# A change to a kernel

A Trainium2 kernel in raw Bass. Each change is traced through the code before it is run; then its result is given, and at the end why.

## The inputs

The reference program's inputs, by name, type and shape:

~~~text
dense_ctx: float32 [2048, 16]
ids: int32 [2048, 32]
tbl_0: float32 [12500, 64]
tbl_1: float32 [1000, 64]
tbl_2: float32 [12500, 64]
tbl_3: float32 [1250, 64]
tbl_4: float32 [1250, 64]
tbl_5: float32 [12500, 64]
tbl_6: float32 [12500, 64]
tbl_7: float32 [12500, 64]
tbl_8: float32 [1250, 64]
tbl_9: float32 [1000, 64]
tbl_10: float32 [12500, 64]
tbl_11: float32 [12500, 64]
tbl_12: float32 [1000, 64]
tbl_13: float32 [1250, 64]
tbl_14: float32 [125000, 64]
tbl_15: float32 [12500, 64]
tbl_16: float32 [12500, 64]
tbl_17: float32 [1250, 64]
tbl_18: float32 [12500, 64]
tbl_19: float32 [1250, 64]
tbl_20: float32 [1000, 64]
tbl_21: float32 [125000, 64]
tbl_22: float32 [1000, 64]
tbl_23: float32 [12500, 64]
tbl_24: float32 [1250, 64]
tbl_25: float32 [1000, 64]
tbl_26: float32 [12500, 64]
tbl_27: float32 [1000, 64]
tbl_28: float32 [1250, 64]
tbl_29: float32 [12500, 64]
tbl_30: float32 [12500, 64]
tbl_31: float32 [12500, 64]
W_top1: float32 [272, 512]
b_top1: float32 [512]
W_top2: float32 [512, 256]
b_top2: float32 [256]
W_top3: float32 [256, 1]
L0_rec_kernel: float32 [64, 496, 64]
L0_rec_W: float32 [256, 496]
L0_rec_b: float32 [256]
~~~

## The kernel

This version passes the check below.

~~~python
from contextlib import ExitStack
import concourse.bass as bass
from concourse import mybir
NUM_FIELDS = 32
EMB = 64
BATCH = 2048
DENSE = 16
D1 = 256
H1 = 512
H2 = 256
P = 128
COLS = 512
DOUBLES = NUM_FIELDS // 2
CHUNK_TILES = (1, 1, 2, 4, 4, 4)
CHUNKS = [(sum(CHUNK_TILES[:i]), tiles) for i, tiles in enumerate(CHUNK_TILES)]
NCHUNKS = len(CHUNKS)
assert sum(CHUNK_TILES) * P == BATCH
SLOTS = []
for _m in range(1, DOUBLES):
    SLOTS += [(_m, _j) for _j in range(_m)]
    if _m % 4 == 3:
        SLOTS += [(_m - 2, None), (_m, None)]
NSLOTS = len(SLOTS)
FIRST_SLOT = {m: SLOTS.index((m, 0)) for m in range(1, DOUBLES)}
SLOT_BLOCK = []
BLOCKS = []
for _m, _j in SLOTS:
    SLOT_BLOCK.append(len(BLOCKS))
    BLOCKS += [(_m, None, 0)] if _j is None else [(_m, _j, 0), (_m, _j, 1)]
NBLOCKS = len(BLOCKS)
NQUADS = NBLOCKS // 4
assert NBLOCKS == 248
GROUP_QUADS = 16
NGROUPS = -(-NQUADS // GROUP_QUADS)
PHASE = 4
NPHASES = NSLOTS // PHASE
RING = 3
PROD_BLOCKS = 16
PROD_QUADS = PROD_BLOCKS // 4
TURNS_AHEAD = 4
SPARE_AT = 2 * (NQUADS - (NGROUPS - 1) * GROUP_QUADS)
SPARE = 32 - SPARE_AT
assert 4 * SPARE == DENSE
LAYER_TERMS = [NGROUPS] * 4 + [4] * 2 + [2]
NOUTS = len(LAYER_TERMS)
H1_OUTS, H2_OUTS = 4, 6
FIRST_LAYER_PHASE = 2
K_PIECES = [(1, 3), (4, 5), (6, 7), (8, 9), (10, 11), (12, 13), (14, 14), (15, 15)]
def row_slots(m):
    return [s for s, (row, j) in enumerate(SLOTS) if row == m and j is not None]
def piece_range(piece):
    first, last = K_PIECES[piece]
    start = FIRST_SLOT[first]
    end = FIRST_SLOT[last + 1] if last + 1 < DOUBLES else NSLOTS
    return start, end
def piece_of(s):
    return next(n for n in range(len(K_PIECES)) if piece_range(n)[0] <= s < piece_range(n)[1])
def last_slot_of_double(j):
    return max(s for s, (m, p) in enumerate(SLOTS) if j in (m, p) or (p is None and j == m - 1))
LAST_SLOT = [last_slot_of_double(j) for j in range(DOUBLES)]
def pair_index(r, c):
    return r * NUM_FIELDS - r * (r + 1) // 2 + c - r - 1
def block_pairs(n):
    m, j, half = BLOCKS[n]
    if j is None:
        return (2 * m, 2 * m + 1), (2 * m - 2, 2 * m - 1)
    return (2 * j, 2 * m + half), (2 * j + 1, 2 * m + half)
def sum_rows():
    rows = [0] * (NGROUPS * P)
    for n in range(NBLOCKS):
        quad = n // 4
        at = quad // GROUP_QUADS * P + n % 4 * 32 + 2 * (quad % GROUP_QUADS)
        rows[at:at + 2] = [pair_index(*pair) for pair in block_pairs(n)]
    return rows
def quads_done(phase):
    if phase < 0:
        return 0
    if phase >= NPHASES - 1:
        return NQUADS
    return SLOT_BLOCK[(phase + 1) * PHASE] // 4
def program():
    steps = [("fold", 0, 0)]
    steps += [("turn", 0, j) for j in range(TURNS_AHEAD)]
    for i in range(NCHUNKS):
        for phase in range(NPHASES):
            steps += [("slot", i, s) for s in range(phase * PHASE, (phase + 1) * PHASE)]
            if i == 0:
                turned = [j for j in range(TURNS_AHEAD, DOUBLES) if FIRST_SLOT[j] // PHASE - 1 == phase]
            else:
                turned = [TURNS_AHEAD + phase] if TURNS_AHEAD + phase < DOUBLES else []
            steps += [("turn", i, j) for j in turned]
            if i + 1 < NCHUNKS and phase >= NPHASES - TURNS_AHEAD:
                steps.append(("turn", i + 1, phase - NPHASES + TURNS_AHEAD))
            if phase == 0 and i > 0:
                steps += [("sum", i - 1, q) for q in range(quads_done(NPHASES - 2), NQUADS)]
            steps += [("sum", i, q) for q in range(quads_done(phase - 2), quads_done(phase - 1))]
            if i > 0 and 0 <= phase - FIRST_LAYER_PHASE < NOUTS:
                steps.append(("layer", i - 1, phase - FIRST_LAYER_PHASE))
    steps += [("sum", NCHUNKS - 1, q) for q in range(quads_done(NPHASES - 2), NQUADS)]
    steps += [("layer", NCHUNKS - 1, k) for k in range(NOUTS)]
    return steps
PROGRAM = program()
SHARED = [step for step in PROGRAM if step[0] in ("turn", "layer")]
SHARED_USE = {step: n for n, step in enumerate(SHARED)}
def turns_before(n):
    return sum(step[0] == "turn" for step in SHARED[:n])
def layers_before(n):
    return sum(step[0] == "layer" for step in SHARED[:n])
TURN_USE = {step[1:]: n for n, step in enumerate(step for step in SHARED if step[0] == "turn")}
def wait(engine, semaphore, count):
    if count > 0:
        engine.wait_ge(semaphore, count)
def build(nc, tables, ids, dense_t, k_slots, w_cols, l0_b, w_top1, b_top1, w_top2, b_top2, w_top3, out):
    fp32 = mybir.dt.float32
    i32 = mybir.dt.int32
    u32 = mybir.dt.uint32
    ALU = mybir.AluOpType
    ACT = mybir.ActivationFunctionType
    with ExitStack() as ctx:
        def sb(name, shape, dt=fp32):
            return ctx.enter_context(nc.sbuf_tensor(name, shape, dt))
        def psum(name, shape):
            return ctx.enter_context(nc.psum_tensor(name, shape, fp32))
        def sem(name):
            return ctx.enter_context(nc.semaphore(name))
        k_sb = sb("k_sb", [P, NSLOTS, P])
        emb = sb("emb", [P, DOUBLES, 4, 2, EMB])
        emb_t = sb("emb_t", [P, DOUBLES, COLS])
        prod = sb("prod", [P, PROD_BLOCKS, COLS])
        ids_sb = sb("ids_sb", [P, BATCH // P, NUM_FIELDS], i32)
        ident = sb("ident", [P, P])
        pair_sel = sb("pair_sel", [P, 62])
        w_comb_sb = sb("w_comb_sb", [P, NGROUPS, H1])
        b_comb_sb = sb("b_comb_sb", [P, H1 // P])
        w2_sb = sb("w2_sb", [P, H1 // P, H2])
        w3_sb = sb("w3_sb", [P, H2 // P])
        l0_b_sb = sb("l0_b_sb", [P, D1 // P])
        b1_sb = sb("b1_sb", [P, H1 // P])
        b2_sb = sb("b2_sb", [P, H2 // P])
        sums_sb = sb("sums_sb", [P, NGROUPS, COLS])
        h1_sb = sb("h1_sb", [P, H1 // P, COLS])
        h2_sb = sb("h2_sb", [P, H2 // P, COLS])
        y_sb = sb("y_sb", [1, BATCH])
        w_cols_sb, w1_sb = h1_sb[:, 0:D1 // P, :], h1_sb[:, D1 // P:, :]
        bilinear = psum("bilinear", [P, 2 * RING, COLS])
        sums = psum("sums", [P, COLS])
        shared = psum("shared", [P, COLS])
        s_ids = [sem(f"s_ids{n}") for n in range(2)]
        s_k = [sem(f"s_k{n}") for n in range(len(K_PIECES))]
        s_factors = sem("s_factors")
        s_weights = sem("s_weights")
        s_consts = sem("s_consts")
        s_ident = sem("s_ident")
        s_folded = sem("s_folded")
        s_folded_out = sem("s_folded_out")
        s_gathered = [sem(f"s_gathered{j}") for j in range(DOUBLES)]
        s_turned = sem("s_turned")
        s_emb_t = sem("s_emb_t")
        s_bilinear = sem("s_bilinear")
        s_prod = sem("s_prod")
        s_summed = sem("s_summed")
        s_sums_out = sem("s_sums_out")
        s_dense = sem("s_dense")
        s_layer = sem("s_layer")
        s_layer_out = sem("s_layer_out")
        s_stored = sem("s_stored")
        def cols(i):
            return CHUNKS[i][1] * P
        def gathered_count(i):
            return 32 * (CHUNKS[i][0] + CHUNKS[i][1])
        block = ctx.enter_context(nc.Block())
        @block.sync
        def _(sp):
            ids_by_tile = ids.rearrange("(t p) f -> p t f", p=P)
            sp.dma_start(ids_sb[:, 0:1, :], ids_by_tile[:, 0:1, :]).then_inc(s_ids[0], 16)
            for piece in range(len(K_PIECES)):
                start, end = piece_range(piece)
                sp.dma_start(k_sb[:, start:end, :], k_slots[:, start:end, :]).then_inc(s_k[piece], 16)
                if piece == 0:
                    sp.dma_start(ids_sb[:, 1:, :], ids_by_tile[:, 1:, :]).then_inc(s_ids[1], 16)
            for i in range(NCHUNKS):
                at = CHUNKS[i][0] * P
                sp.wait_ge(s_sums_out, (i + 1) * NGROUPS)
                for b in range(4):
                    sp.dma_start(sums_sb[32 * b + SPARE_AT:32 * (b + 1), NGROUPS - 1, 0:cols(i)],
                                 dense_t[b * SPARE:(b + 1) * SPARE, at:at + cols(i)]).then_inc(s_dense, 16)
            sp.wait_ge(s_layer_out, NCHUNKS * NOUTS)
            sp.dma_start(out, y_sb[:]).then_inc(s_stored, 16)
            sp.wait_ge(s_stored, 16)
        @block.gpsimd
        def _(pool):
            pool.wait_ge(s_ids[0], 16)
            for i, (start, tiles) in enumerate(CHUNKS):
                if i == 1:
                    pool.wait_ge(s_consts, 1)
                    pool.wait_ge(s_ids[1], 16)
                for j in range(DOUBLES):
                    if i > 0:
                        pool.wait_ge(s_turned, TURN_USE[i - 1, j] + 1)
                    for f in (2 * j, 2 * j + 1):
                        for t in range(tiles):
                            nc.gpsimd.indirect_dma_start(
                                emb[:, j, t, f % 2, :], None, tables[f],
                                bass.IndirectOffsetOnAxis(ap=ids_sb[:, start + t, f:f + 1].bitcast(u32), axis=0),
                            ).then_inc(s_gathered[j], 16)
                    if i == 0 and j == 0:
                        pool.wait_ge(s_consts, 1)
                        nc.gpsimd.affine_select(out=ident[:], in_=ident[:], compare_op=ALU.not_equal, fill=1.0,
                                                base=0, pattern=[[-1, P]], channel_multiplier=1).then_inc(s_ident, 1)
        @block.scalar
        def _(act):
            factors = (
                (w_cols_sb, w_cols.rearrange("(k p) n -> p k n", p=P)),
                (w1_sb, w_top1[0:D1, :].rearrange("(k p) n -> p k n", p=P)),
                (l0_b_sb[:], l0_b),
                (b1_sb[:], b_top1),
            )
            for dst, src in factors:
                act.dma_start(dst, src).then_inc(s_factors, 16)
            weights = [
                (w2_sb[:], w_top2.rearrange("(g p) n -> p g n", p=P)),
                (w3_sb[:], w_top3),
                (b2_sb[:], b_top2),
            ]
            for b in range(4):
                weights.append((w_comb_sb[32 * b + SPARE_AT:32 * (b + 1), NGROUPS - 1, :],
                                w_top1[D1 + b * SPARE:D1 + (b + 1) * SPARE, :]))
            for dst, src in weights:
                act.dma_start(dst, src).then_inc(s_weights, 16)
            def turn_out(i, j):
                act.wait_ge(s_turned, TURN_USE[i, j] + 1)
                if i > 0:
                    act.wait_ge(s_prod, (i - 1) * NSLOTS + LAST_SLOT[j] + 1)
                nc.scalar.activation(emb_t[:, j, 0:cols(i)], shared[:, 0:cols(i)], ACT.Copy).then_inc(s_emb_t, 1)
            def group_out(i, g):
                act.wait_ge(s_summed, i * NQUADS + min(GROUP_QUADS * (g + 1), NQUADS))
                wait(act, s_layer, (i - 1) * NOUTS + H1_OUTS)
                nc.scalar.activation(sums_sb[:, g, 0:cols(i)], sums[:, 0:cols(i)], ACT.Copy).then_inc(s_sums_out, 1)
            def layer_out(i, k):
                n = cols(i)
                act.wait_ge(s_layer, i * NOUTS + k + 1)
                if k < H1_OUTS:
                    nc.scalar.activation(h1_sb[:, k, 0:n], shared[:, 0:n], ACT.Relu,
                                         bias=b_comb_sb[:, k:k + 1]).then_inc(s_layer_out, 1)
                elif k < H2_OUTS:
                    m = k - H1_OUTS
                    nc.scalar.activation(h2_sb[:, m, 0:n], shared[:, 0:n], ACT.Relu,
                                         bias=b2_sb[:, m:m + 1]).then_inc(s_layer_out, 1)
                else:
                    at = CHUNKS[i][0] * P
                    nc.scalar.activation(y_sb[:, at:at + n], shared[0:1, 0:n], ACT.Copy).then_inc(s_layer_out, 1)
            for kind, i, which in PROGRAM:
                if kind == "turn":
                    turn_out(i, which)
                elif kind == "sum" and ((which + 1) % GROUP_QUADS == 0 or which == NQUADS - 1):
                    group_out(i, which // GROUP_QUADS)
                elif kind == "layer":
                    layer_out(i, which)
        @block.vector
        def _(dve):
            nc.vector.memset(ident[:], 0.0).then_inc(s_consts, 1)
            nc.vector.memset(pair_sel[:], 0.0).then_inc(s_consts, 1)
            dve.wait_ge(s_consts, 2)
            nc.vector.memset(pair_sel[0:EMB, 30:31], 1.0).then_inc(s_consts, 1)
            nc.vector.memset(pair_sel[EMB:P, 31:32], 1.0).then_inc(s_consts, 1)
            dve.wait_ge(s_factors, 16 * 4)
            dve.wait_ge(s_folded, 1)
            nc.vector.tensor_tensor(b_comb_sb[:], shared[:, 0:H1 // P], b1_sb[:], ALU.add).then_inc(s_folded_out, 1)
            for at, g in enumerate(reversed(range(NGROUPS))):
                dve.wait_ge(s_folded, at + 2)
                if g == NGROUPS - 1:
                    parts_out = [slice(32 * b, 32 * b + SPARE_AT) for b in range(4)]
                else:
                    parts_out = [slice(0, P)]
                for rows in parts_out:
                    last = nc.vector.tensor_copy(w_comb_sb[rows, g, :], bilinear[rows, g, :])
                last.then_inc(s_folded_out, 1)
            def multiply(i, s):
                m, j = SLOTS[s]
                n = cols(i)
                g = i * NSLOTS + s
                bank = 2 * (g % RING)
                quad = i * NQUADS + SLOT_BLOCK[s] // 4
                at = (i * NBLOCKS + SLOT_BLOCK[s]) % PROD_BLOCKS
                wait(dve, s_summed, quad - PROD_QUADS + 1)
                dve.wait_ge(s_bilinear, g + 1)
                if j is None:
                    nc.vector.tensor_tensor(prod[EMB:P, at, 0:n], bilinear[EMB:P, bank, 0:n],
                                            emb_t[EMB:P, m - 1, 0:n], ALU.mult)
                    last = nc.vector.tensor_tensor(prod[0:EMB, at, 0:n], bilinear[0:EMB, bank + 1, 0:n],
                                                   emb_t[0:EMB, m, 0:n], ALU.mult)
                else:
                    last = nc.vector.tensor_tensor(prod[:, at:at + 2, 0:n], bilinear[:, bank:bank + 2, 0:n],
                                                   emb_t[:, j:j + 1, 0:n].to_broadcast([P, 2, n]), ALU.mult)
                last.then_inc(s_prod, 1)
            for kind, i, which in PROGRAM:
                if kind == "slot":
                    multiply(i, which)
        @block.tensor
        def _(pe):
            def fold():
                pe.wait_ge(s_factors, 16 * 4)
                for m in range(H1 // P):
                    for k in range(D1 // P):
                        last = nc.tensor.matmul(shared[:, m:m + 1], w1_sb[:, k, m * P:(m + 1) * P],
                                                l0_b_sb[:, k:k + 1], start=k == 0, stop=k == D1 // P - 1)
                last.then_inc(s_folded, 1)
                for g in reversed(range(NGROUPS)):
                    for k in range(D1 // P):
                        last = nc.tensor.matmul(bilinear[:, g, :], w_cols_sb[:, k, g * P:(g + 1) * P], w1_sb[:, k, :],
                                                start=k == 0, stop=k == D1 // P - 1)
                    last.then_inc(s_folded, 1)
                pe.wait_ge(s_consts, 4)
                pe.wait_ge(s_ident, 1)
                pe.wait_ge(s_folded_out, 1 + NGROUPS)
            def shared_bank_free(use):
                wait(pe, s_emb_t, turns_before(use))
                wait(pe, s_layer_out, layers_before(use))
            def turn(i, j):
                shared_bank_free(SHARED_USE["turn", i, j])
                pe.wait_ge(s_gathered[j], gathered_count(i))
                for t in range(CHUNKS[i][1]):
                    last = nc.tensor.transpose(shared[:, t * P:(t + 1) * P], emb[:, j, t, :, :], ident[:])
                last.then_inc(s_turned, 1)
            def slot(i, s):
                m, j = SLOTS[s]
                n = cols(i)
                g = i * NSLOTS + s
                bank = 2 * (g % RING)
                if i == 0 and (s == 0 or piece_of(s) != piece_of(s - 1)):
                    pe.wait_ge(s_k[piece_of(s)], 16)
                if j == 0:
                    pe.wait_ge(s_emb_t, TURN_USE[i, m] + 1)
                wait(pe, s_prod, g - RING + 1)
                low = m if j is not None else m - 1
                nc.tensor.matmul(bilinear[:, bank, 0:n], k_sb[0:EMB, s, :], emb_t[0:EMB, low, 0:n],
                                 start=True, stop=True)
                nc.tensor.matmul(bilinear[:, bank + 1, 0:n], k_sb[EMB:P, s, :], emb_t[EMB:P, m, 0:n],
                                 start=True, stop=True).then_inc(s_bilinear, 1)
            def slot_of_block(n):
                return max(s for s in range(NSLOTS) if SLOT_BLOCK[s] <= n)
            def sum_quad(i, quad):
                n = cols(i)
                group, pos = divmod(quad, GROUP_QUADS)
                if pos == 0:
                    wait(pe, s_sums_out, i * NGROUPS + group)
                pe.wait_ge(s_prod, i * NSLOTS + slot_of_block(4 * quad + 3) + 1)
                at = (i * NBLOCKS + 4 * quad) % PROD_BLOCKS
                for b in range(4):
                    last = nc.tensor.matmul(sums[32 * b:32 * b + 32, 0:n], pair_sel[:, 30 - 2 * pos:62 - 2 * pos],
                                            prod[:, at + b, 0:n], start=pos == 0,
                                            stop=pos == GROUP_QUADS - 1 or quad == NQUADS - 1,
                                            tile_position=(0, 32 * b))
                last.then_inc(s_summed, 1)
            def layer(i, k):
                n = cols(i)
                if i == 0 and k == 0:
                    pe.wait_ge(s_weights, 16 * 7)
                shared_bank_free(SHARED_USE["layer", i, k])
                if k < H1_OUTS:
                    pe.wait_ge(s_sums_out, (i + 1) * NGROUPS)
                elif k < H2_OUTS:
                    pe.wait_ge(s_layer_out, i * NOUTS + H1_OUTS)
                else:
                    pe.wait_ge(s_layer_out, i * NOUTS + H2_OUTS)
                for term in range(LAYER_TERMS[k]):
                    if k < H1_OUTS:
                        if term == NGROUPS - 1:
                            pe.wait_ge(s_dense, (i + 1) * (16 * 4))
                        weights, x = w_comb_sb[:, term, k * P:(k + 1) * P], sums_sb[:, term, 0:n]
                    elif k < H2_OUTS:
                        weights, x = w2_sb[:, term, (k - H1_OUTS) * P:(k - H1_OUTS + 1) * P], h1_sb[:, term, 0:n]
                    else:
                        weights, x = w3_sb[:, term:term + 1], h2_sb[:, term, 0:n]
                    last = nc.tensor.matmul(shared[0:weights.shape[1], 0:n], weights, x,
                                            start=term == 0, stop=term == LAYER_TERMS[k] - 1)
                last.then_inc(s_layer, 1)
            for kind, i, which in PROGRAM:
                if kind == "fold":
                    fold()
                elif kind == "turn":
                    turn(i, which)
                elif kind == "slot":
                    slot(i, which)
                elif kind == "sum":
                    sum_quad(i, which)
                elif kind == "layer":
                    layer(i, which)
def kernel(**inputs):
    import numpy as np
    import concourse.bacc as bacc
    from concourse.bass_utils import run_bass_kernel_spmd
    nc = bacc.Bacc("TRN2", target_bir_lowering=False, num_devices=1)
    arrays = {}
    def give(name, a):
        a = np.ascontiguousarray(a)
        arrays[name] = a
        return nc.dram_tensor(name, a.shape, mybir.dt.from_np(a.dtype), kind="ExternalInput").ap()
    def columns(v):
        return np.asarray(v).reshape(-1, P).T
    tables = [give(f"table_{f}", inputs[f"tbl_{f}"]) for f in range(NUM_FIELDS)]
    ids = give("ids", inputs["ids"])
    dense_t = give("dense_t", np.asarray(inputs["dense_ctx"]).T)
    k = np.asarray(inputs["L0_rec_kernel"])
    operands = np.zeros((2, EMB, NSLOTS, 2, EMB), k.dtype)
    for s, (m, j) in enumerate(SLOTS):
        if j is None:
            operands[0, :, s, 1] = k[:, pair_index(2 * m - 2, 2 * m - 1), :].T
            operands[1, :, s, 0] = k[:, pair_index(2 * m, 2 * m + 1), :]
        else:
            for half in range(2):
                for r in range(2):
                    operands[half, :, s, r] = k[:, pair_index(2 * j + r, 2 * m + half), :]
    k_slots = give("k_slots", operands.reshape(P, NSLOTS, P))
    w_cols = give("w_cols", np.asarray(inputs["L0_rec_W"])[:, sum_rows()])
    l0_b = give("l0_b", columns(inputs["L0_rec_b"]))
    w_top1 = give("w_top1", inputs["W_top1"])
    b_top1 = give("b_top1", columns(inputs["b_top1"]))
    w_top2 = give("w_top2", inputs["W_top2"])
    b_top2 = give("b_top2", columns(inputs["b_top2"]))
    w_top3 = give("w_top3", columns(inputs["W_top3"]))
    out = nc.dram_tensor("out", (1, BATCH), mybir.dt.float32, kind="ExternalOutput").ap()
    build(nc, tables, ids, dense_t, k_slots, w_cols, l0_b, w_top1, b_top1, w_top2, b_top2, w_top3, out)
    r = run_bass_kernel_spmd(nc, [arrays], core_ids=[0])
    return np.asarray(r.results[0]["out"]).reshape(BATCH, 1)
~~~

## The check

Each version is built for the chip and then run in the instruction-level simulator with its race detector on. The run must end, and the outputs must be finite and agree with the reference within bounds. A version can fail by a data race, a semaphore race, a deadlock, NaN or inf, wrong values, a read of memory that it has not written, or a refusal by the build. The simulator fills memory that was never written with NaN and refuses most reads of bytes that still belong to an earlier tile.

## Change 1, to the kernel above

~~~diff
--- before.py
+++ after.py
@@ -11,7 +11,7 @@
 P = 128
 COLS = 512
 DOUBLES = NUM_FIELDS // 2
-CHUNK_TILES = (1, 1, 2, 4, 4, 4)
+CHUNK_TILES = (2, 2, 4, 4, 4)
 CHUNKS = [(sum(CHUNK_TILES[:i]), tiles) for i, tiles in enumerate(CHUNK_TILES)]
 NCHUNKS = len(CHUNKS)
 assert sum(CHUNK_TILES) * P == BATCH
~~~

### Trace

1. The diff has one hunk. `CHUNK_TILES` goes from six entries, (1, 1, 2, 4, 4, 4), to five, (2, 2, 4, 4, 4). It reaches `CHUNKS`, `NCHUNKS`, `PROGRAM`, `SHARED_USE`, `TURN_USE`, `cols(i)`, `gathered_count(i)`, the gather loop over `ids_sb` and `emb`, and every per-chunk semaphore count. No buffer shape changes.

2. Derived constants. The sum is 2+2+4+4+4 = 16 and 16·128 = 2048, so the assert holds. `CHUNKS` becomes (0,2), (2,2), (4,4), (8,4), (12,4). `cols` is 256, 256, 512, 512, 512, never over `COLS`. `emb` has four tile positions and the largest chunk has four tiles. A 512-column fp32 matmul output is one PSUM bank. Bounds close.

3. Gather counts. Each double of chunk i issues 2·tiles gathers of 16 each, which is 32·tiles. For chunk 0 that is 64, and `gathered_count(0)` = 32·(0+2) = 64. For chunk 1 it is 32·4 = 128, matching 64+64. For chunk 4 it is 32·16 = 512. Can chunk i+1 fill chunk i's count? The pool first runs `pool.wait_ge(s_turned, TURN_USE[i - 1, j] + 1)`, and that transpose itself waited for the full earlier count. This closes.

4. Ring counts. `g = i * NSLOTS + s`, `quad` and `at` depend on the chunk index and not on its width. Wider chunk 0 only changes n from 128 to 256. With `NSLOTS` = 128 less the block split, `NBLOCKS` = 248 and `PROD_BLOCKS` = 16, chunk 1 starts at 248 % 16 = 8 both before and after. The s_prod, s_summed and s_sums_out waits keep their values per chunk. The final waits, `NCHUNKS * NOUTS` = 35 layers and 5·4 dense DMAs, match five trips. No cycle appears here.

5. Correction to step 4: the number of slots is not needed there. It is 120 pair slots plus 8 self slots, which is 128, and 120·2+8 = 248 blocks, in agreement with the assert.

6. Index loads. The sync queue writes tile 0 by `sp.dma_start(ids_sb[:, 0:1, :], ids_by_tile[:, 0:1, :]).then_inc(s_ids[0], 16)`. After K piece 0 it writes tiles 1 to 15 by `sp.dma_start(ids_sb[:, 1:, :], ids_by_tile[:, 1:, :]).then_inc(s_ids[1], 16)`. The literal split is at tile 1 and does not follow `CHUNK_TILES`.

7. Who reads tile 1 first, and after which wait? The pool begins with `pool.wait_ge(s_ids[0], 16)`. In trip i=0, start is 0 and tiles is 2, so j=0, f=0 issues t=0 with `ids_sb[:, 0, 0:1]`, then t=1 with `ids_sb[:, 1, 0:1]`. The latter bytes belong to the second DMA. The wait `pool.wait_ge(s_ids[1], 16)` stands under `if i == 1:`, after all 64 gathers of chunk 0. In the earlier tuple chunk 0 had only t=0, so the split and the wait agreed.

8. Does anything else order that pair? Between the start and the t=1 gather the pool has no other wait. `pool.wait_ge(s_consts, 1)` comes after j=0's gathers and is raised by a VectorE memset, unrelated to ids. s_ids[0] covers only the first DMA. The Trainium skill's DMA page says DMAs are ordered only by a full completion semaphore, not by sharing a queue or engine. Even if it were otherwise, the second ids DMA is issued after K piece 0 and after the first. So the write of `ids_sb[:, 1:, :]` and the chunk 0 reads of tile 1 are unordered.

9. How it shows. Tile 1's load follows K piece 0, rows 1 to 3: 8 slots, 8·128·4 = 4096 bytes per partition, 512 KiB in all. The ids load adds 15·32·4 = 1920 bytes per partition. The second gather can be issued soon after the tile 0 load completes, while that larger traffic is in flight. The early gathers may thus take unwritten index bytes, which would be NaN fill and perhaps out-of-range rows. The missing order itself holds on every schedule; the stale bytes depend on timing.

10. Remaining places. Chunk 1 onward waits s_ids[1] before tiles 2 and up, so those reads are ordered. Dense columns use `at` and `cols(i)`, which tile 2048 exactly. The layers' reuse of `h1_sb`, which first holds the fold weights, still sits behind the `s_folded_out` wait in `fold()`.

11. Weighing: the one fault is the unordered read of `ids_sb[:, 1, f]` in chunk 0 against its load. The forecast is a data race from the race detector; a refused read of unwritten indices is the lesser possibility, and wrong values come after.

Verdict before the run: it fails with a data race (chance of passing: 3 in 100).

### Result

The version failed with a data race.

~~~text
RaceCondition: Single-core race (core 0)
READ(ids_sb) without proper synchronization with prior op WRITE(ids_sb) that updates s_ids1 to 16, but this READ only waited on s_ids1 >= 0. The prior op is SDMA packets on HWDGE queue of SP (qSPDynamicHW) engines 0,1,2,3,4,5,6,7,8,9,10,11,12,13,14,15 (#2 on engine 0).
Prior Instruction I-54 :  SP DMACopy out=[dt.int32@ids_sb_set+32:[[512, 128], [32, 15], [1, 32]]] in=[dt.int32@ids_set+4096:[[32, 128], [4096, 15], [1, 32]]] queue=qSPDynamicHW mode=Copy oob_is_err=True cce_op=AluOpType.bypass single_packet=False ant_dge_precooked=True  update:S[s_ids1]+=16
Current Instruction I-98 :  PL DMACopy out=[dt.float32@emb_set+128:[[8192, 128], [1, 64]]] in=[dt.float32@table_0_set:[[64, 12500], [1, 64]], dt.uint32@ids_sb_set+32:[[512, 128], [1, 1]], R[Pool_last_index_96]] queue=qPoolDynamic mode=Copy oob_is_err=True cce_op=AluOpType.bypass single_packet=False ant_dge_precooked=False  update:S[s_gathered0]+=16
~~~

## Trying a fix

Step 7 found this fault. I-54 is the load of `ids_sb[:, 1:, :]` that raises s_ids1 to 16; I-98 is the Pool gather reading `ids_sb_set+32`, tile 1, having waited on s_ids1 >= 0. The first load must cover every tile of chunk 0.

~~~diff
--- before.py
+++ after.py
@@ -173,10 +173,10 @@
         def _(sp):
             ids_by_tile = ids.rearrange("(t p) f -> p t f", p=P)
-            sp.dma_start(ids_sb[:, 0:1, :], ids_by_tile[:, 0:1, :]).then_inc(s_ids[0], 16)
+            sp.dma_start(ids_sb[:, 0:CHUNK_TILES[0], :], ids_by_tile[:, 0:CHUNK_TILES[0], :]).then_inc(s_ids[0], 16)
             for piece in range(len(K_PIECES)):
                 start, end = piece_range(piece)
                 sp.dma_start(k_sb[:, start:end, :], k_slots[:, start:end, :]).then_inc(s_k[piece], 16)
                 if piece == 0:
-                    sp.dma_start(ids_sb[:, 1:, :], ids_by_tile[:, 1:, :]).then_inc(s_ids[1], 16)
+                    sp.dma_start(ids_sb[:, CHUNK_TILES[0]:, :], ids_by_tile[:, CHUNK_TILES[0]:, :]).then_inc(s_ids[1], 16)
             for i in range(NCHUNKS):
                 at = CHUNKS[i][0] * P
~~~

Tiles 0 and 1 now land under `s_ids[0]`, which the pool awaits before any gather; tiles 2 to 15 land under `s_ids[1]`, awaited before chunk 1, which starts at tile 2. The two loads stay disjoint, each still adds 16, and no buffer grows. The race stopped the run early, so a second fault in the wider chunks could still show, but the gather, ring and layer counts all follow `CHUNKS`. Chance of passing: 94 in 100.

The patched version passed the check.

The run confirms that the split at `CHUNK_TILES[0]` orders both tiles; the patched version was not run on a chip. It cures the fault and keeps the change whole. It gives up starting the tile 0 gathers before tile 1's ids have landed. "The first load must cover every tile of chunk 0" is too strong: waiting for `s_ids[1]` before the first tile 1 gather would also order that read. The code shows no other literal split to mend.

## Why change 1 failed

The deciding rule is on the DMA page of the Trainium skill: only the full completion count says that a DMA's data has landed, so a wait for the first ids load's count does not show that the second load has landed. Before the change, chunk 0 had one tile, exactly what the first load brings, and later chunks came after the `s_ids[1]` wait. The results on a chip could be wrong too: nothing in the failing code holds the gather back, so it may take stale indices and fetch wrong rows. This was not tried on a chip.

The trace in hindsight. The forecast of a data race was right. Steps 7 and 8 decided it and hold: the first finds the misplaced wait, the second rules out any other order. Recounted: 64 gathers in chunk 0 (16·2·2), 120 + 8 = 128 slots, 248 blocks, 248 % 16 = 8, 8 slots or 512 KiB in K piece 0, 1920 bytes of later ids per partition. Step 9's "NaN fill and perhaps out-of-range rows" was a guess about timing; the run reported the missing order and no such value. The patched version changes only the ids split, so its pass supports the closings of steps 2 to 5 and 10 in the simulator.

To carry over. When the first entry of a chunk list grows, look for loads split at a literal that matched its old value, and check that each read in the first chunk is ordered after the load of the tile it reads.
